# A change to a kernel

A Trainium2 kernel in raw Bass. Each change is traced through the code before it is run; then its result is given, and at the end why.

## The inputs

From the reference program:

~~~python
kernel_name = 'mk_seq_postln_d1_jaxref_r4_2e2900'
_drawn_inputs = setup_inputs
def setup_inputs(seed: int=0):
    np.random.seed(seed)
    _w = jnp.asarray
    def _L0_attn_setup():
        import jax, jax.numpy as jnp
        import numpy as np
        D_MODEL = 256
        N_HEADS = 16
        D_K = D_MODEL // N_HEADS
        D_V = D_MODEL // N_HEADS
        key = jax.random.key(seed)
        ks = jax.random.split(key, 9)
        B, S = (4, 512)
        s = 1.0 / np.sqrt(D_MODEL)
        return {'x': jax.random.normal(ks[0], (B, S, D_MODEL), dtype=jnp.float32), 'w_q': jax.random.uniform(ks[1], (D_MODEL, N_HEADS * D_K), jnp.float32, -s, s), 'b_q': jax.random.uniform(ks[2], (N_HEADS * D_K,), jnp.float32, -s, s), 'w_k': jax.random.uniform(ks[3], (D_MODEL, N_HEADS * D_K), jnp.float32, -s, s), 'b_k': jax.random.uniform(ks[4], (N_HEADS * D_K,), jnp.float32, -s, s), 'w_v': jax.random.uniform(ks[5], (D_MODEL, N_HEADS * D_V), jnp.float32, -s, s), 'b_v': jax.random.uniform(ks[6], (N_HEADS * D_V,), jnp.float32, -s, s), 'w_o': jax.random.uniform(ks[7], (N_HEADS * D_V, D_MODEL), jnp.float32, -s, s), 'b_o': jax.random.uniform(ks[8], (D_MODEL,), jnp.float32, -s, s)}
    _L0_attn_in = _L0_attn_setup()
    def _L0_ffn_setup():
        import jax, jax.numpy as jnp
        import numpy as np
        B, T, C, I, E = (4, 512, 256, 704, 7)
        def _swiglu(h, w1, w2, w3):
            return jax.nn.silu(h @ w1.T) * (h @ w3.T) @ w2.T
        key = jax.random.key(seed)
        ks = jax.random.split(key, 9)
        sc_c = 1.0 / np.sqrt(C)
        sc_i = 1.0 / np.sqrt(I)
        return {'x': jax.random.normal(ks[0], (B, T, C), jnp.float32), 'router_w': jax.random.normal(ks[1], (E, C), jnp.float32) * sc_c, 'routing_bias': jnp.zeros((E,), jnp.float32), 'sw1': jax.random.normal(ks[2], (I, C), jnp.float32) * sc_c, 'sw2': jax.random.normal(ks[3], (C, I), jnp.float32) * sc_i, 'sw3': jax.random.normal(ks[4], (I, C), jnp.float32) * sc_c, 'ew1': jax.random.normal(ks[5], (E, I, C), jnp.float32) * sc_c, 'ew2': jax.random.normal(ks[6], (E, C, I), jnp.float32) * sc_i, 'ew3': jax.random.normal(ks[7], (E, I, C), jnp.float32) * sc_c}
    _L0_ffn_in = _L0_ffn_setup()
    _d = {'L0_attn_x': _L0_attn_in['x'], 'L0_attn_w_q': _L0_attn_in['w_q'], 'L0_attn_b_q': _L0_attn_in['b_q'], 'L0_attn_w_k': _L0_attn_in['w_k'], 'L0_attn_b_k': _L0_attn_in['b_k'], 'L0_attn_w_v': _L0_attn_in['w_v'], 'L0_attn_b_v': _L0_attn_in['b_v'], 'L0_attn_w_o': _L0_attn_in['w_o'], 'L0_attn_b_o': _L0_attn_in['b_o'], 'L0_ffn_router_w': _L0_ffn_in['router_w'], 'L0_ffn_routing_bias': _L0_ffn_in['routing_bias'], 'L0_ffn_sw1': _L0_ffn_in['sw1'], 'L0_ffn_sw2': _L0_ffn_in['sw2'], 'L0_ffn_sw3': _L0_ffn_in['sw3'], 'L0_ffn_ew1': _L0_ffn_in['ew1'], 'L0_ffn_ew2': _L0_ffn_in['ew2'], 'L0_ffn_ew3': _L0_ffn_in['ew3']}
    _x0 = _d['L0_attn_x']
    _d['L0_attn_x'] = jax.random.normal(jax.random.fold_in(jax.random.key(seed), 1), (8, 512, 256), dtype=_x0.dtype)
    del _x0
    return _d
def setup_inputs(seed=0):
    import zlib
    import numpy as np
    out = dict(_drawn_inputs(seed))
    spreads = {'L0_ffn_routing_bias': (0.0, 0.1)}
    factors = {'L0_attn_b_q': 5.827, 'L0_attn_b_k': 8.0}
    for name, (base, spread) in spreads.items():
        noise = np.random.default_rng([zlib.crc32(name.encode()), seed]).standard_normal(out[name].shape)
        drawn = base * np.exp(spread * noise) if base else spread * noise
        out[name] = jnp.asarray(drawn.astype(out[name].dtype))
    for name, factor in factors.items():
        out[name] = (out[name] * factor).astype(out[name].dtype)
    return out
~~~

## The kernel

This version passes the check below. Parts that the changes do not touch are left out, as marked.

~~~python
from contextlib import ExitStack
import concourse.bass as bass
from concourse import mybir
ALU = mybir.AluOpType
ACT = mybir.ActivationFunctionType
AX_X = mybir.AxisListType.X
F32 = mybir.dt.float32
BF16 = mybir.dt.bfloat16
I32 = mybir.dt.int32
U32 = mybir.dt.uint32
P = 128
B, S, D = 8, 512, 256
H, DH = 16, 16
TOK = B * S
TT = TOK // P
NT = S // P
KD = D // P
QH = 4
NQ = H // QH
QUADS = B * NQ
I, E = 704, 7
NW = E + 1
UP = 2 * I
KI = -(-I // P)
LAST = I - (KI - 1) * P
UPW, DNW = KD * UP, KI * D
SLOT = UPW + DNW
PIECE = I // 2
RT = TT + E
SORTED = RT * P
SCALE = 0.25
EPS = 1e-5
MASKED = -1e30
K_PARTS = (0, 0, 1, 1, 0, 2)
Q_PARTS = (0, 1, 0, 1, 2, 0)
NP_ = len(K_PARTS)
SR = NP_ * DH
SM = SR + 3
def wait(eng, sem, count):
    if not isinstance(count, int) or count > 0:
        eng.wait_ge(sem, count)
def block_kernel(nc, x, w_qkv, b_qk, b_v, w_o, b_o, w_r, b_r, w_sets, out):
    with ExitStack() as ctx:
        def sb(name, shape, dt=F32):
            return ctx.enter_context(nc.sbuf_tensor(name, shape, dt))
        def sem(name):
            return ctx.enter_context(nc.semaphore(name))
        qk_parts = nc.dram_tensor("qk_parts", [2, 3, QUADS * QH * DH, S], BF16, kind="Internal").ap()
        rows_in = nc.dram_tensor("rows_in", [TOK + SORTED, D], F32, kind="Internal").ap()
        rows_out = nc.dram_tensor("rows_out", [TOK + SORTED, D], F32, kind="Internal").ap()
        weights = sb("weights", [P, NW * SLOT])
        res = sb("res", [P, TT, D])
        work = sb("work", [P, 6144])
        EARLY = 4
        place = [EARLY * SLOT]
        def carve(words):
            at = place[0]
            place[0] += words
            assert place[0] <= NW * SLOT
            return weights[:, at:at + words]
        v_all = carve(B * NT * D).rearrange("p (b n c) -> p b n c", b=B, n=NT)
# ... lines 62 to 69 left out
        q_st = [carve(QH * S // 2).bitcast(BF16).rearrange("p (h n) -> p h n", h=QH) for _ in range(NQ)]
        k_st = [carve(QH * S // 2).bitcast(BF16).rearrange("p (h n) -> p h n", h=QH) for _ in range(NQ)]
        place[0] = EARLY * SLOT
        RING = 4
# ... lines 74 to 78 left out
        x1 = [carve(D) for _ in range(RING)]
        x1T = [carve(D).rearrange("p (k n) -> p k n", k=KD) for _ in range(RING)]
        y_own = weights[:, 0:TT * D].rearrange("p (t c) -> p t c", t=TT)
        probs = work[:, 0:4096].rearrange("p (j h n) -> p j h n", j=2, h=QH)
        o_sb = work[:, 4096:4608]
        v_ext = [work[:, 4608 + 512 * i:5120 + 512 * i].rearrange("p (n h d) -> p n h d", n=NT, h=QH) for i in range(2)]
        f_x = [work[:, 256 * i:256 * (i + 1)] for i in range(2)]
        f_xT = [work[:, 512 + 256 * i:768 + 256 * i].rearrange("p (k n) -> p k n", k=KD) for i in range(2)]
        f_s = work[:, 1024:1024 + I]
# ... lines 88 to 91 left out
        ident_bf = sb("ident_bf", [P, P], BF16)
        zeros = sb("zeros", [P, D])
        ones = sb("ones", [P, P])
        mask_q = sb("mask_q", [P, P], BF16)
        mask_k = sb("mask_k", [P, P], BF16)
        before = sb("before", [P, P], BF16)
        ones_bf = sb("ones_bf", [P, P], BF16)
        bqk = sb("bqk", [P, 4])
# ... lines 100 to 102 left out
        wr = sb("wr", [P, KD, E])
        br = sb("br", [P, E])
        negmax = [sb(f"negmax{i}", [P, QH * NT]) for i in range(2)]
        m_rest = sb("m_rest", [P, QH * NT])
        m_parts = sb("m_parts", [P, P], BF16)
        m_rows = sb("m_rows", [3 * QH * NT, P], BF16)
        rden = sb("rden", [P, NT * QH])
# ... lines 110 to 113 left out
        TE = TT * E
# ... lines 115 to 128 left out
        ps = ctx.enter_context(nc.psum_tensor("ps", [P, 8, 512], F32))
        consts_in = sem("consts_in")
        wqkv_in = sem("wqkv_in")
        consts_made = sem("consts_made")
        pool_step = sem("pool_step")
        x_loaded = [sem(f"x_loaded{i}") for i in range(2)]
# ... lines 135 to 147 left out
        max_found = sem("max_found")
# ... lines 149 to 152 left out
        m_placed = sem("m_placed")
        scored = sem("scored")
        exped = sem("exped")
        v_ready = sem("v_ready")
        pv_done = sem("pv_done")
        o_copied = sem("o_copied")
        o_turned = sem("o_turned")
# ... lines 160 to 206 left out
        qk_rows = QH * DH
        qk_store = qk_parts.rearrange("w t r n -> w r t n")
        block = ctx.enter_context(nc.Block())
        U = 2 * NT
        STEPS = NQ * U
        M_TURN, S_LAG = 9, 12
        PV_LAG, O_COPY, O_TURN = S_LAG + 3, S_LAG + 10, S_LAG + 11
        def item(b, s, lag):
            d, n = divmod(s - lag, STEPS)
            if isinstance(b, int) and not 0 <= b + d < B:
                return None
            if lag == 0 and d < 0:
                return None
            return b + d, n
        CT = 8
        PROJ_LAG, NORM_LAG, STORE_LAG, X1_LAG, LOGIT_LAG = 1, 2, 3, 4, 5
        def tile_rounds(eng, body):
            def one(b):
                for s in range(CT):
                    def at(lag, b=b, s=s):
                        d, n = divmod(s - lag, CT)
                        if isinstance(b, int) and not 0 <= b + d < TT // CT:
                            return None
                        return (b + d) * CT + n, n, b + d
                    body(at)
# ... lines 232 to 235 left out
        FT = TT + RT
        UP_LAG, DOWN_LAG = 1, 2
        STEADY = 4
        def ffn_steps(eng, body, last_lag):
            def one(s, par, first):
                body(s, par, lambda lag: first - lag < TT)
# ... lines 242 to 254 left out
        def inside(s, lag):
            return not isinstance(s, int) or 0 <= s - lag < FT
        def final_rounds(eng, body):
            for r in range(RING):
                body(r, r, 0)
            with eng.Fori(1, TT // RING) as i:
                for r in range(RING):
                    body(RING * i + r, r, i)
        def rounds(eng, body):
            def one(b):
                for s in range(STEPS):
                    body(b, s)
            one(0)
            with eng.Fori(1, B) as b:
                one(b)
            one(B)
        @block.sync
        def _(sp):
            for dst, src in ((bqk, b_qk), (bv, b_v), (bo, b_o), (br, b_r)):
                sp.dma_start(dst[:], src).then_inc(consts_in, 16)
            sp.dma_start(wo[:], w_o).then_inc(consts_in, 16)
            sp.dma_start(wr[:], w_r).then_inc(consts_in, 16)
            sp.dma_start(wqkv, w_qkv).then_inc(wqkv_in, 16)
            sp.wait_ge(pool_step, 5)
            sp.dma_start(rows_in[TOK:TOK + SORTED].rearrange("(t p) c -> p t c", p=P),
                         zeros[:].unsqueeze(1).broadcast_to([P, RT, D])).then_inc(zero_rows, 16)
            def proj_batch(i, par):
                b = 2 * i + par
                wait(sp, x_turned, b - 1)
                sp.dma_start(x_in[par], x[bass.ds(b * NT, NT)].rearrange("n p c -> p n c")).then_inc(x_loaded[par], 16)
            def store_batch(b):
                for m in range(4):
                    sp.wait_ge(low_made, 4 * b + m + 1)
                    sp.dma_start(qk_store[m // 2, bass.ds((4 * b + 2 * (m % 2)) * qk_rows, P)],
                                 parts[m % 2]).then_inc(parts_stored[m % 2], 16)
# ... lines 290 to 298 left out
            def load_stack(b, q):
                wait(sp, scored, U * (NQ * b + q - NQ + 1))
                for t in range(NP_):
                    for side, st, which in ((0, q_st, Q_PARTS), (1, k_st, K_PARTS)):
                        src = qk_parts[side, which[t], bass.ds((NQ * b + q) * qk_rows, qk_rows)]
                        sp.dma_start(st[q][t * DH:(t + 1) * DH], src.rearrange("(h d) n -> d h n", h=QH)
                                     ).then_inc(stack_loaded[q], 16)
            def place_max(b, q):
                sp.wait_ge(m_copied, NQ * b + q + 1)
                sp.dma_start(q_st[q][SR:SM].rearrange("p h n -> p (h n)"), m_rows[:]).then_inc(m_placed, 16)
            for i in range(2):
                sp.wait_ge(parts_stored[i], 16 * 2 * B)
# ... lines 311 to 313 left out
            def stacks(b):
                for q in range(NQ):
                    if q < 2:
                        load_stack(b, q + 2)
                    elif not (isinstance(b, int) and b == B - 1):
                        load_stack(b + 1, q - 2)
                    place_max(b, q)
# ... lines 321 to 325 left out
            def residual(at):
                if t := at(0):
                    T, n, _ = t
                    wait(sp, xb_made, T - RING + 1)
                    sp.dma_start(x_res[n % RING], x[bass.ds(T, 1)].rearrange("o p c -> (o p) c")
                                 ).then_inc(x_res_in[n % RING], 16)
                if t := at(STORE_LAG):
                    T, n, _ = t
                    sp.wait_ge(x1_made, T + 1)
                    sp.dma_start(rows_in[bass.ds(T * P, P)], x1[n % RING]).then_inc(x1_stored[n % RING], 16)
# ... lines 336 to 338 left out
            def expert(s, par, shared):
                if inside(s, 0):
                    if isinstance(s, int) and s == TT:
                        sp.wait_ge(scattered, 16 * TT)
                    wait(sp, fx_turned, s - 1)
                    sp.dma_start(f_x[par], rows_in[bass.ds(s * P, P)]).then_inc(fx_loaded[par], 16)
                if inside(s, DOWN_LAG + 1):
                    t = s - DOWN_LAG - 1
                    sp.wait_ge(y_copied, t + 1)
                    sp.dma_start(rows_out[bass.ds(t * P, P)], f_y[1 - par]).then_inc(y_stored[1 - par], 16)
            ffn_steps(sp, expert, DOWN_LAG + 1)
            sp.wait_ge(h_turned, FT)
            def final(T, r, i):
                wait(sp, shared_added, T - RING + 1)
                sp.dma_start(x_res[r], rows_out[bass.ds(T * P, P)]).then_inc(ysh_in[r], 16)
            def final_store(T, r, i):
                sp.wait_ge(fin_made, T + 1)
                sp.dma_start(out[bass.ds(T * P, P)], x1[r]).then_inc(out_stored[r], 16)
            for r in range(RING):
                final(r, r, 0)
# ... lines 359 to 367 left out
        def _(pool):
            pool.memset(zeros[:], 0.0).then_inc(pool_step, 1)
            pool.memset(ones[:], 1.0).then_inc(pool_step, 1)
            pool.memset(ones_bf[:], 1.0).then_inc(pool_step, 1)
            pool.memset(m_parts[:], 0.0).then_inc(pool_step, 1)
            pool.memset(eps[:], EPS).then_inc(pool_step, 1)
            pool.wait_ge(pool_step, 5)
            z = zeros[:, 0:P]
            for dst in (ident, ident_bf):
                pool.affine_select(dst[:], z, [[-1, P]], ALU.not_equal, 1.0, 0, 1).then_inc(consts_made, 1)
            pool.affine_select(mask_q[:], z, [[-1, P]], ALU.is_ge, MASKED, 0, 1).then_inc(consts_made, 1)
            pool.affine_select(mask_k[:], z, [[1, P]], ALU.is_ge, MASKED, 0, -1).then_inc(consts_made, 1)
            pool.affine_select(before[:], ones[:], [[1, P]], ALU.is_gt, 0.0, 0, -1).then_inc(consts_made, 1)
            def middle(b):
                for m in range(4):
                    pool.wait_ge(rest_made, 4 * b + m + 1)
                    pool.tensor_tensor(parts[m % 2][:, 1], rest[m % 2], zeros[:, 0:1].broadcast_to([P, S]),
                                       ALU.add).then_inc(mid_made, 1)
            with pool.Fori(0, B) as b:
                middle(b)
            def attend(b):
                for q in range(NQ):
                    g = NQ * b + q
                    wait(pool, pv_done, NT * (g - 1) + 2 if not isinstance(g, int) or g > 1 else 0)
                    pool.wait_ge(v_kept, 2 * B)
                    pool.tensor_copy(v_ext[q % 2][:, :, :, 0:DH],
                                     v_all[:, bass.ds(b, 1), :, q * QH * DH:(q + 1) * QH * DH]
                                     .rearrange("p o n (h d) -> p (o n) h d", h=QH)).then_inc(v_ready, 1)
                    pool.wait_ge(max_found, U * (g + 1))
                    wait(pool, m_turned, g)
                    n = QH * NT
                    nm = negmax[q % 2]
                    none = zeros[:, 0:n]
                    pool.tensor_tensor(m_parts[:, 0:n], nm[:], none, ALU.add).then_inc(m_step, 1)
                    pool.wait_ge(m_step, 3 * g + 1)
                    pool.tensor_tensor(m_rest[:], nm[:], m_parts[:, 0:n], ALU.subtract).then_inc(m_step, 1)
                    pool.wait_ge(m_step, 3 * g + 2)
                    pool.tensor_tensor(m_parts[:, n:2 * n], m_rest[:], none, ALU.add).then_inc(m_step, 1)
                    pool.wait_ge(m_step, 3 * g + 3)
                    pool.tensor_tensor(m_parts[:, 2 * n:3 * n], m_rest[:], m_parts[:, n:2 * n],
                                       ALU.subtract).then_inc(m_split, 1)
            attend(0)
            with pool.Fori(1, B) as b:
                attend(b)
            pool.wait_ge(att_kept, QUADS)
            def residual(at):
                kept, new = at(STORE_LAG), at(0)
                if kept:
                    pool.wait_ge(x1_made, kept[0] + 1)
                if new:
                    T, n, b = new
                    r = n % RING
                    wait(pool, att_turned, T - RING + 1)
                    wait(pool, sum_made, T - RING + 1)
                    pool.wait_ge(x_res_in[r], 16 * (b * (CT // RING) + n // RING + 1))
                    pool.tensor_tensor(xb[r], x_res[r], bo[:], ALU.add).then_inc(xb_made, 1)
                    pool.tensor_copy(att_in[r], res[:, bass.ds(T, 1)].rearrange("p o c -> p (o c)")).then_inc(att_staged, 1)
                if kept:
                    T, n, _ = kept
                    pool.tensor_copy(res[:, bass.ds(T, 1)].rearrange("p o c -> p (o c)"), x1[n % RING]).then_inc(x1_kept, 1)
            tile_rounds(pool, residual)
            pool.iota(route[3], [[0, TT], [-1, E]], E + 1, 0, allow_small_or_imprecise_dtypes=True).then_inc(iotas_made, 1)
            pool.iota(step128, [[0, E], [P, TT]], 0, 0, allow_small_or_imprecise_dtypes=True).then_inc(iotas_made, 1)
            pool.iota(tile_no, [[1, RT], [0, E]], 0, 0, allow_small_or_imprecise_dtypes=True).then_inc(iotas_made, 1)
            pool.wait_ge(zero_rows, 16)
            pool.wait_ge(routed, 1)
# ... lines 434 to 443 left out
                                        ).then_inc(gathered[T % RING], 16)
        @block.scalar
        def _(act):
            for e in range(EARLY):
                act.dma_start(weights[:, e * SLOT:(e + 1) * SLOT], w_sets[e]).then_inc(w_loaded[0], 16)
            act.sem_inc(exped, 2)
            act.sem_inc(o_copied, 1)
            act.wait_ge(consts_in, 16 * 6)
            def project(i, par):
                b = 2 * i + par
                act.wait_ge(x_turned, b + 1)
                wait(act, v_projected, b - 1)
                for k in range(KD):
                    act.activation(xT[par][:, k], ps[:, k], ACT.Copy).then_inc(xT_copied, 1)
                for m in range(4):
                    n = 4 * b + m
                    act.wait_ge(qk_projected, n + 1)
                    wait(act, rest_made, n - 1)
                    act.activation(qk32[m % 2], ps[:, 2 + m], ACT.Identity, bias=bqk[:, m:m + 1]).then_inc(qk_read, 1)
                    if not isinstance(b, int) or n >= 2:
                        wait(act, parts_stored[m % 2], 16 * (2 * b + m // 2))
                    act.activation(parts[m % 2][:, 0], ps[:, 2 + m], ACT.Identity,
                                   bias=bqk[:, m:m + 1]).then_inc(qk_read, 1)
# ... lines 467 to 471 left out
            def step(b, s):
                if (t := item(b, s, O_COPY)) and t[1] % U == 0:
                    g = NQ * t[0] + t[1] // U
                    act.wait_ge(pv_done, NT * (g + 1) + 2)
                    act.wait_ge(o_turned, g + 1)
                    act.activation(o_sb, ps[:, 6], ACT.Copy).then_inc(o_copied, 1)
                if (t := item(b, s, S_LAG)):
                    g, u = NQ * t[0] + t[1] // U, t[1] % U
                    j, pair = u // 2, u % 2
                    act.wait_ge(scored, U * g + u + 1)
                    act.wait_ge(pv_done, NT * g + j + 1)
                    n = S - j * P
                    act.activation(probs[:, j % 2, 2 * pair:2 * pair + 2, 0:n],
                                   ps[:, 2 + 2 * (u % 2):4 + 2 * (u % 2), 0:n], ACT.Exp, scale=SCALE).then_inc(exped, 1)
                if (t := item(b, s, M_TURN)) and t[1] % U == 0:
                    g = NQ * t[0] + t[1] // U
                    act.wait_ge(m_turned, g + 1)
                    wait(act, m_placed, 16 * g)
                    n = 3 * QH * NT
                    act.activation(m_rows[:], ps[0:n, 7, 0:P // 2].bitcast(BF16), ACT.Copy).then_inc(m_copied, 1)
            rounds(act, step)
            def residual(at):
                if t := at(0):
                    T, n, _ = t
                    act.wait_ge(att_turned, T + 1)
                    act.activation(attT[n % RING], ps[:, n % 2, 0:D].rearrange("p (k n) -> p k n", k=KD), ACT.Copy
                                   ).then_inc(attT_copied, 1)
                if t := at(NORM_LAG):
                    T, n, _ = t
                    act.wait_ge(var_made, T + 1)
                    act.activation(std[n % RING][:], stats[n % RING][:, 7:8], ACT.Sqrt, bias=eps[:]).then_inc(std_made, 1)
                if t := at(X1_LAG):
                    T, n, _ = t
                    act.wait_ge(x1_turned, T + 1)
                    act.activation(x1T[n % RING], ps[:, 4 + n % 2, 0:D].rearrange("p (k n) -> p k n", k=KD), ACT.Copy
                                   ).then_inc(x1T_copied, 1)
# ... lines 508 to 541 left out
            def final(T, r, i):
                act.wait_ge(var_made, TT + T + 1)
                act.activation(std[r][:], stats[r][:, 7:8], ACT.Sqrt, bias=eps[:]).then_inc(std_made, 1)
            final_rounds(act, final)
        @block.vector
        def _(v):
            v.wait_ge(consts_in, 16 * 6)
            def project(b):
                for m in range(4):
                    n = 4 * b + m
                    v.wait_ge(qk_read, 2 * (n + 1))
                    wait(v, low_made, n - 1)
                    v.tensor_tensor(rest[m % 2], qk32[m % 2], parts[m % 2][:, 0], ALU.subtract).then_inc(rest_made, 1)
                    v.wait_ge(mid_made, n + 1)
                    v.tensor_tensor(parts[m % 2][:, 2], rest[m % 2], parts[m % 2][:, 1], ALU.subtract
                                    ).then_inc(low_made, 1)
                v.wait_ge(v_projected, b + 1)
                dst = v_all[:, bass.ds(b, 1)].rearrange("p o (a n) c -> p (o a) n c", a=2)
                for a in range(2):
                    v.tensor_tensor(dst[:, a], ps[:, 6 + a].rearrange("p (n c) -> p n c", n=2),
                                    bv[:].unsqueeze(1).broadcast_to([P, 2, D]), ALU.add).then_inc(v_kept, 1)
            project(0)
            with v.Fori(1, B) as b:
# ... lines 565 to 568 left out
            for q in range(NQ):
                v.memset(k_st[q][SR:SM], 1.0).then_inc(ones_rows, 1)
            for i in range(2):
                v.memset(v_ext[i][:, :, :, DH:2 * DH], 1.0).then_inc(ones_rows, 1)
            def step(b, s):
                if (t := item(b, s, 0)):
                    g, u = NQ * t[0] + t[1] // U, t[1] % U
                    i, pair = u // 2, u % 2
                    q = t[1] // U
                    v.wait_ge(max_scored, U * g + u + 1)
                    if u == 0:
                        wait(v, m_split, g - 1)
                    nm = negmax[q % 2][:].rearrange("p (h t) -> p h t", h=QH)
                    v.tensor_reduce(nm[:, 2 * pair:2 * pair + 2, i:i + 1], ps[:, 0:2, 0:(i + 1) * P], AX_X, ALU.max,
                                    negate=True).then_inc(max_found, 1)
                if (t := item(b, s, O_TURN + 1)) and t[1] % U == 0:
                    bb, q = t[0], t[1] // U
                    g = NQ * bb + q
                    v.wait_ge(o_turned, g + 2)
                    o = ps[:, 7].rearrange("p (t h d) -> p t h d", t=NT, h=QH)
                    v.reciprocal(rden[:].rearrange("p (t h) -> p t h", t=NT), o[:, :, :, DH]).then_inc(rden_made, 1)
                    v.wait_ge(rden_made, g + 1)
                    dst = res[:, bass.ds(NT * bb, NT), q * QH * DH:(q + 1) * QH * DH]
                    v.tensor_tensor(dst.rearrange("p t (h d) -> p t h d", h=QH), o[:, :, :, 0:DH],
                                    rden[:].rearrange("p (t h) -> p t h", t=NT).unsqueeze(3)
                                    .broadcast_to([P, NT, QH, DH]), ALU.mult).then_inc(att_kept, 1)
            rounds(v, step)
            v.wait_ge(consts_in, 16 * 6)
            def residual(at):
                new, old = at(PROJ_LAG), at(NORM_LAG)
                if old:
                    v.wait_ge(stats_made, old[0] + 1)
                if new:
                    T, n, _ = new
                    v.wait_ge(out_projected, T + 1)
                    v.wait_ge(xb_made, T + 1)
                    v.tensor_tensor(hid[n % RING], ps[:, 2 + n % 2, 0:D], xb[n % RING], ALU.add).then_inc(sum_made, 1)
                if old:
                    st = stats[old[1] % RING]
                    v.bn_aggr(st[:, 6:8], st[:, 0:6]).then_inc(var_made, 1)
                if new:
                    v.wait_ge(sum_made, T + 1)
                    v.bn_stats(stats[n % RING][:, 0:6], hid[n % RING]).then_inc(stats_made, 1)
                if old:
                    T, n, b = old
                    r = n % RING
                    v.wait_ge(std_made, T + 1)
                    v.reciprocal(rstd[r][:], std[r][:]).then_inc(rstd_made, 1)
                    v.wait_ge(rstd_made, T + 1)
                    wait(v, x1_turned, T - RING + 1)
                    wait(v, x1_kept, T - RING + 1)
                    wait(v, x1_stored[r], 16 * (b * (CT // RING) + n // RING))
                    v.tensor_scalar(x1[r], hid[r], stats[r][:, 6:7], rstd[r][:], ALU.subtract, ALU.mult
                                    ).then_inc(x1_made, 1)
            tile_rounds(v, residual)
            steps = [0]
            def link(ins):
                steps[0] += 1
                ins.then_inc(route_step, 1)
                v.wait_ge(route_step, steps[0])
            def over_e(c):
                return c.unsqueeze(2).broadcast_to([P, TT, E])
            def over_t(c):
                return c.unsqueeze(1).broadcast_to([P, TT, E])
# ... lines 633 to 682 left out
            def tile_of(a, T):
                return a[:, bass.ds(T, 1)].rearrange("p o c -> p (o c)")
            def normalize(T, r, i):
                v.wait_ge(std_made, TT + T + 1)
                v.reciprocal(rstd[r][:], std[r][:]).then_inc(rstd_made, 1)
                v.wait_ge(rstd_made, TT + T + 1)
                wait(v, out_stored[r], 16 * i)
                v.tensor_scalar(x1[r], hid[r], stats[r][:, 6:7], rstd[r][:], ALU.subtract, ALU.mult).then_inc(fin_made, 1)
# ... lines 691 to 710 left out
            normalize(TT - 1, RING - 1, TT // RING - 1)
        @block.tensor
        def _(pe):
            pe.sem_inc(pv_done, 2)
            pe.sem_inc(o_turned, 1)
            pe.wait_ge(consts_made, 5)
            pe.wait_ge(consts_in, 16 * 6)
            pe.wait_ge(wqkv_in, 16)
            def project(i, par):
                b = 2 * i + par
                pe.wait_ge(x_loaded[par], 16 * (i + 1))
                wait(pe, xT_copied, KD * b)
                for k in range(KD):
                    for n in range(NT):
                        mm = pe.transpose(ps[:, k, n * P:(n + 1) * P], x_in[par][:, n, k * P:(k + 1) * P], ident[:])
                mm.then_inc(x_turned, 1)
                pe.wait_ge(xT_copied, KD * (b + 1))
                for m in range(4):
                    wait(pe, qk_read, 2 * (4 * b + m - 3))
                    for k in range(KD):
                        mm = pe.matmul(ps[:, 2 + m], wqkv[:, k, m * P:(m + 1) * P], xT[par][:, k],
                                       start=k == 0, stop=k == KD - 1)
                    mm.then_inc(qk_projected, 1)
                wait(pe, v_kept, 2 * b)
                for n in range(NT):
                    for k in range(KD):
                        mm = pe.matmul(ps[:, 6 + n // 2, (n % 2) * D:(n % 2 + 1) * D], xT[par][:, k, n * P:(n + 1) * P],
                                       wqkv[:, k, 2 * D:3 * D], start=k == 0, stop=k == KD - 1)
                mm.then_inc(v_projected, 1)
            project(0, 0)
            project(0, 1)
# ... lines 742 to 745 left out
            pe.wait_ge(qk_read, 8 * B)
            pe.wait_ge(ones_rows, NQ + 2)
            def step(b, s):
                if (t := item(b, s, 0)):
                    g, q, u = NQ * t[0] + t[1] // U, t[1] // U, t[1] % U
                    i, pair = u // 2, u % 2
                    if u == 0:
                        pe.wait_ge(stack_loaded[q], 16 * 2 * NP_ * (t[0] + 1))
                    wait(pe, max_found, U * g + u)
                    n = (i + 1) * P
                    for a in range(2):
                        h = 2 * pair + a
                        pe.matmul(ps[:, a, 0:n], q_st[q][0:SR, h, i * P:n], k_st[q][0:SR, h, 0:n], start=True, stop=False)
                        mm = pe.matmul(ps[:, a, i * P:n], ident_bf[:], mask_q[:], start=False, stop=True)
                    mm.then_inc(max_scored, 1)
                if (t := item(b, s, S_LAG)):
                    g, q, u = NQ * t[0] + t[1] // U, t[1] // U, t[1] % U
                    j, pair = u // 2, u % 2
                    if u == 0:
                        pe.wait_ge(m_placed, 16 * (g + 1))
                    pe.wait_ge(exped, U * g + u + 1)
                    n = S - j * P
                    for a in range(2):
                        h = 2 * pair + a
                        dst = ps[:, 2 + 2 * (u % 2) + a]
                        pe.matmul(dst[:, 0:n], k_st[q][0:SM, h, j * P:(j + 1) * P], q_st[q][0:SM, h, j * P:S],
                                  start=True, stop=False)
                        mm = pe.matmul(dst[:, 0:P], ident_bf[:], mask_k[:], start=False, stop=True)
                    mm.then_inc(scored, 1)
                if (t := item(b, s, PV_LAG)) and t[1] % 2 == 0:
                    g, q, j = NQ * t[0] + t[1] // U, t[1] // U, t[1] % U // 2
                    pe.wait_ge(exped, U * g + 2 * j + 4)
                    if j == 0:
                        pe.wait_ge(v_ready, g + 1)
                        pe.wait_ge(o_copied, g + 1)
                    for h in range(QH):
                        mm = pe.matmul(ps[32 * h:32 * h + 32, 6, j * P:S], v_ext[q % 2][:, j, h],
                                       probs[:, j % 2, h, 0:S - j * P], start=j == 0, stop=j == NT - 1)
                    mm.then_inc(pv_done, 1)
                if (t := item(b, s, M_TURN)) and t[1] % U == 0:
                    g = NQ * t[0] + t[1] // U
                    pe.wait_ge(m_split, g + 1)
                    wait(pe, att_kept, g - 1)
                    pe.transpose(ps[:, 7, 0:P // 2].bitcast(BF16), m_parts[:], ident_bf[:]).then_inc(m_turned, 1)
                if (t := item(b, s, O_TURN)) and t[1] % U == 0:
                    g = NQ * t[0] + t[1] // U
                    pe.wait_ge(o_copied, g + 2)
                    wait(pe, att_kept, g)
                    pe.wait_ge(m_copied, min(g + 2, QUADS) if isinstance(g, int) else g + 2)
                    for n in range(NT):
                        mm = pe.transpose(ps[:, 7, n * P:(n + 1) * P], o_sb[:, n * P:(n + 1) * P], ident[:])
                    mm.then_inc(o_turned, 1)
            rounds(pe, step)
            pe.wait_ge(att_kept, QUADS)
            def residual(at):
                if t := at(0):
                    T, n, _ = t
                    pe.wait_ge(att_staged, T + 1)
                    wait(pe, attT_copied, T - 1)
                    for k in range(KD):
                        mm = pe.transpose(ps[:, n % 2, k * P:(k + 1) * P], att_in[n % RING][:, k * P:(k + 1) * P], ident[:])
                    mm.then_inc(att_turned, 1)
                if t := at(PROJ_LAG):
                    T, n, _ = t
                    pe.wait_ge(attT_copied, T + 1)
                    wait(pe, sum_made, T - 1)
                    for k in range(KD):
                        mm = pe.matmul(ps[:, 2 + n % 2, 0:D], attT[n % RING][:, k], wo[:, k], start=k == 0, stop=k == KD - 1)
                    mm.then_inc(out_projected, 1)
                if t := at(X1_LAG):
                    T, n, _ = t
                    pe.wait_ge(x1_made, T + 1)
                    wait(pe, x1T_copied, T - 1)
                    for k in range(KD):
                        mm = pe.transpose(ps[:, 4 + n % 2, k * P:(k + 1) * P], x1[n % RING][:, k * P:(k + 1) * P], ident[:])
                    mm.then_inc(x1_turned, 1)
                if t := at(LOGIT_LAG):
                    T, n, _ = t
                    pe.wait_ge(x1T_copied, T + 1)
                    for k in range(KD):
                        mm = pe.matmul(ps[:, 6, bass.ds(T * E, E)], x1T[n % RING][:, k], wr[:, k], start=k == 0, stop=k == KD - 1)
                    mm.then_inc(logits_made, 1)
            tile_rounds(pe, residual)
            def rank_tokens():
                pe.wait_ge(onehot_made, 1)
                pe.matmul(ps[:, 0, 0:TE], before[:], onehot_bf, start=True, stop=False)
                for T in range(TT - 1):
                    left = TT - 1 - T
                    pe.matmul(ps[:, 0, (T + 1) * E:TE].rearrange("p (t e) -> p t e", t=left), ones_bf[:],
                              onehot_bf[:, T * E:(T + 1) * E].unsqueeze(1).broadcast_to([P, left, E]),
                              start=False, stop=T == TT - 2)
                pe.matmul(ps[:, 1, 0:TE], ones_bf[:], onehot_bf, start=True, stop=True).then_inc(counted, 1)
# ... lines 838 to 886 left out
def kernel(**inputs):
# ... lines 888 to 892 left out
    def by_rows(w):
        return w.reshape(*w.shape[:-2], -1, P, w.shape[-1]).swapaxes(-3, -2)
    def on_all(t):
        return np.broadcast_to(t, (P, t.size))
# ... lines 897 to 917 left out
    for name, t in laid.items():
        arrays[f"in_{name}"] = np.ascontiguousarray(t)
        args[name] = nc.dram_tensor(f"in_{name}", t.shape, mb.dt.float32, kind="ExternalInput").ap()
    out = nc.dram_tensor("out_rows", (TOK, D), mb.dt.float32, kind="ExternalOutput").ap()
# ... lines 922 to 925 left out
~~~

## The check

Each version is built for the chip and then run in the instruction-level simulator with its race detector on. The run must end, and the outputs must be finite and agree with the reference within bounds. A version can fail by a data race, a semaphore race, a deadlock, NaN or inf, wrong values, a read of memory that it has not written, or a refusal by the build. The simulator fills memory that was never written with NaN and refuses most reads of bytes that still belong to an earlier tile. The race detector takes semaphore waits and drains, with what follows from them, as order. Queue order serves between TensorE's matmuls and transposes, except in the row-tile case below; on another engine it does not order a compute instruction's write after an earlier compute instruction's read, whatever the distance. It also counts as data races, when nothing orders them, two engines on one PSUM bank and 32-partition quadrant, reads included; two matmuls from different row tiles of one tiling mode into one bank and quadrant; and two Pool instructions in which different Q7 cores both read or both write the same 16 partitions, the cores being counted from each operand's start partition. A wait on an engine's compute instruction covers its earlier compute instructions. Most reads of SBUF or PSUM bytes last written under another tensor's name are refused, padding included.

## Change 1, to the kernel above

~~~diff
--- before.py
+++ after.py
@@ -50,7 +50,7 @@
         rows_out = nc.dram_tensor("rows_out", [TOK + SORTED, D], F32, kind="Internal").ap()
         weights = sb("weights", [P, NW * SLOT])
         res = sb("res", [P, TT, D])
-        work = sb("work", [P, 6144])
+        work = sb("work", [P, 6656])
         EARLY = 4
         place = [EARLY * SLOT]
         def carve(words):
@@ -79,9 +79,10 @@
         x1 = [carve(D) for _ in range(RING)]
         x1T = [carve(D).rearrange("p (k n) -> p k n", k=KD) for _ in range(RING)]
         y_own = weights[:, 0:TT * D].rearrange("p (t c) -> p t c", t=TT)
-        probs = work[:, 0:4096].rearrange("p (j h n) -> p j h n", j=2, h=QH)
-        o_sb = work[:, 4096:4608]
-        v_ext = [work[:, 4608 + 512 * i:5120 + 512 * i].rearrange("p (n h d) -> p n h d", n=NT, h=QH) for i in range(2)]
+        p_at = [QH * (j * S - P * j * (j - 1) // 2) for j in range(NT + 1)]
+        probs = [work[:, p_at[j]:p_at[j + 1]].rearrange("p (h n) -> p h n", h=QH) for j in range(NT)]
+        o_sb = work[:, 5120:5632]
+        v_ext = [work[:, 5632 + 512 * i:6144 + 512 * i].rearrange("p (n h d) -> p n h d", n=NT, h=QH) for i in range(2)]
         f_x = [work[:, 256 * i:256 * (i + 1)] for i in range(2)]
         f_xT = [work[:, 512 + 256 * i:768 + 256 * i].rearrange("p (k n) -> p k n", k=KD) for i in range(2)]
         f_s = work[:, 1024:1024 + I]
@@ -92,8 +93,9 @@
         ident_bf = sb("ident_bf", [P, P], BF16)
         zeros = sb("zeros", [P, D])
         ones = sb("ones", [P, P])
+        huge = sb("huge", [P, P])
         mask_q = sb("mask_q", [P, P], BF16)
-        mask_k = sb("mask_k", [P, P], BF16)
+        keep_k = sb("keep_k", [P, P])
         before = sb("before", [P, P], BF16)
         ones_bf = sb("ones_bf", [P, P], BF16)
         bqk = sb("bqk", [P, 4])
@@ -153,6 +155,7 @@
         m_placed = sem("m_placed")
         scored = sem("scored")
         exped = sem("exped")
+        masked = sem("masked")
         v_ready = sem("v_ready")
         pv_done = sem("pv_done")
         o_copied = sem("o_copied")
@@ -207,10 +210,15 @@
         qk_rows = QH * DH
         qk_store = qk_parts.rearrange("w t r n -> w r t n")
         block = ctx.enter_context(nc.Block())
-        U = 2 * NT
+        M_UNITS = [(i, h, n) for i in range(NT) for n in (2 if i < NT // 2 else 1,) for h in range(0, QH, n)]
+        S_UNITS = [(j, h, n) for j in range(NT) for n in (1 if j < NT // 2 else 2,) for h in range(0, QH, n)]
+        U = len(M_UNITS)
+        SLOTS = 3
         STEPS = NQ * U
-        M_TURN, S_LAG = 9, 12
-        PV_LAG, O_COPY, O_TURN = S_LAG + 3, S_LAG + 10, S_LAG + 11
+        assert STEPS % SLOTS == 0
+        S_LAST = {max(u for u in range(U) if S_UNITS[u][0] == j): j for j in range(NT)}
+        M_TURN, S_LAG = 17, 22
+        PV_LAG, O_COPY, O_TURN = S_LAG + 3, S_LAG + 15, S_LAG + 16
         def item(b, s, lag):
             d, n = divmod(s - lag, STEPS)
             if isinstance(b, int) and not 0 <= b + d < B:
@@ -275,7 +283,7 @@
             sp.dma_start(wo[:], w_o).then_inc(consts_in, 16)
             sp.dma_start(wr[:], w_r).then_inc(consts_in, 16)
             sp.dma_start(wqkv, w_qkv).then_inc(wqkv_in, 16)
-            sp.wait_ge(pool_step, 5)
+            sp.wait_ge(pool_step, 6)
             sp.dma_start(rows_in[TOK:TOK + SORTED].rearrange("(t p) c -> p t c", p=P),
                          zeros[:].unsqueeze(1).broadcast_to([P, RT, D])).then_inc(zero_rows, 16)
             def proj_batch(i, par):
@@ -371,12 +379,13 @@
             pool.memset(ones_bf[:], 1.0).then_inc(pool_step, 1)
             pool.memset(m_parts[:], 0.0).then_inc(pool_step, 1)
             pool.memset(eps[:], EPS).then_inc(pool_step, 1)
-            pool.wait_ge(pool_step, 5)
+            pool.memset(huge[:], -MASKED).then_inc(pool_step, 1)
+            pool.wait_ge(pool_step, 6)
             z = zeros[:, 0:P]
             for dst in (ident, ident_bf):
                 pool.affine_select(dst[:], z, [[-1, P]], ALU.not_equal, 1.0, 0, 1).then_inc(consts_made, 1)
             pool.affine_select(mask_q[:], z, [[-1, P]], ALU.is_ge, MASKED, 0, 1).then_inc(consts_made, 1)
-            pool.affine_select(mask_k[:], z, [[1, P]], ALU.is_ge, MASKED, 0, -1).then_inc(consts_made, 1)
+            pool.affine_select(keep_k[:], huge[:], [[1, P]], ALU.is_ge, 0.0, 0, -1).then_inc(consts_made, 1)
             pool.affine_select(before[:], ones[:], [[1, P]], ALU.is_gt, 0.0, 0, -1).then_inc(consts_made, 1)
             def middle(b):
                 for m in range(4):
@@ -385,14 +394,22 @@
                                        ALU.add).then_inc(mid_made, 1)
             with pool.Fori(0, B) as b:
                 middle(b)
-            def attend(b):
-                for q in range(NQ):
-                    g = NQ * b + q
-                    wait(pool, pv_done, NT * (g - 1) + 2 if not isinstance(g, int) or g > 1 else 0)
+            def attend(b, s):
+                if (t := item(b, s, 0)) and t[1] % U == 0:
+                    g, q = NQ * t[0] + t[1] // U, t[1] // U
+                    wait(pool, pv_done, NT * g if not isinstance(g, int) or g > 1 else 0)
                     pool.wait_ge(v_kept, 2 * B)
                     pool.tensor_copy(v_ext[q % 2][:, :, :, 0:DH],
-                                     v_all[:, bass.ds(b, 1), :, q * QH * DH:(q + 1) * QH * DH]
+                                     v_all[:, bass.ds(t[0], 1), :, q * QH * DH:(q + 1) * QH * DH]
                                      .rearrange("p o n (h d) -> p (o n) h d", h=QH)).then_inc(v_ready, 1)
+                if (t := item(b, s, S_LAG)) and t[1] % U in S_LAST:
+                    g, j = NQ * t[0] + t[1] // U, S_LAST[t[1] % U]
+                    pool.wait_ge(exped, U * g + t[1] % U + 1 + SLOTS)
+                    diagonal = probs[j][:, :, 0:P]
+                    pool.tensor_tensor(diagonal, diagonal, keep_k[:].unsqueeze(1).broadcast_to([P, QH, P]), ALU.min
+                                       ).then_inc(masked, 1)
+                if (t := item(b, s, U - 1)) and t[1] % U == 0:
+                    g, q = NQ * t[0] + t[1] // U, t[1] // U
                     pool.wait_ge(max_found, U * (g + 1))
                     wait(pool, m_turned, g)
                     n = QH * NT
@@ -406,9 +423,7 @@
                     pool.wait_ge(m_step, 3 * g + 3)
                     pool.tensor_tensor(m_parts[:, 2 * n:3 * n], m_rest[:], m_parts[:, n:2 * n],
                                        ALU.subtract).then_inc(m_split, 1)
-            attend(0)
-            with pool.Fori(1, B) as b:
-                attend(b)
+            rounds(pool, attend)
             pool.wait_ge(att_kept, QUADS)
             def residual(at):
                 kept, new = at(STORE_LAG), at(0)
@@ -444,11 +459,13 @@
                                         ).then_inc(gathered[T % RING], 16)
         @block.scalar
         def _(act):
+            act.sem_inc(exped, SLOTS)
+            act.sem_inc(o_copied, 1)
+            act.wait_ge(consts_in, 16 * 6)
+            for i in range(2):
+                act.wait_ge(x_loaded[i], 16)
             for e in range(EARLY):
                 act.dma_start(weights[:, e * SLOT:(e + 1) * SLOT], w_sets[e]).then_inc(w_loaded[0], 16)
-            act.sem_inc(exped, 2)
-            act.sem_inc(o_copied, 1)
-            act.wait_ge(consts_in, 16 * 6)
             def project(i, par):
                 b = 2 * i + par
                 act.wait_ge(x_turned, b + 1)
@@ -472,17 +489,17 @@
             def step(b, s):
                 if (t := item(b, s, O_COPY)) and t[1] % U == 0:
                     g = NQ * t[0] + t[1] // U
-                    act.wait_ge(pv_done, NT * (g + 1) + 2)
+                    act.wait_ge(pv_done, NT * (g + 2))
                     act.wait_ge(o_turned, g + 1)
                     act.activation(o_sb, ps[:, 6], ACT.Copy).then_inc(o_copied, 1)
                 if (t := item(b, s, S_LAG)):
                     g, u = NQ * t[0] + t[1] // U, t[1] % U
-                    j, pair = u // 2, u % 2
+                    j, h, n = S_UNITS[u]
+                    w = S - j * P
                     act.wait_ge(scored, U * g + u + 1)
                     act.wait_ge(pv_done, NT * g + j + 1)
-                    n = S - j * P
-                    act.activation(probs[:, j % 2, 2 * pair:2 * pair + 2, 0:n],
-                                   ps[:, 2 + 2 * (u % 2):4 + 2 * (u % 2), 0:n], ACT.Exp, scale=SCALE).then_inc(exped, 1)
+                    act.activation(probs[j][:, h:h + n], ps[:, 3 + t[1] % SLOTS, 0:n * w].rearrange("p (h n) -> p h n", h=n),
+                                   ACT.Exp, scale=SCALE).then_inc(exped, 1)
                 if (t := item(b, s, M_TURN)) and t[1] % U == 0:
                     g = NQ * t[0] + t[1] // U
                     act.wait_ge(m_turned, g + 1)
@@ -572,15 +589,15 @@
                 v.memset(v_ext[i][:, :, :, DH:2 * DH], 1.0).then_inc(ones_rows, 1)
             def step(b, s):
                 if (t := item(b, s, 0)):
-                    g, u = NQ * t[0] + t[1] // U, t[1] % U
-                    i, pair = u // 2, u % 2
-                    q = t[1] // U
+                    g, q, u = NQ * t[0] + t[1] // U, t[1] // U, t[1] % U
+                    i, h, n = M_UNITS[u]
+                    w = (i + 1) * P
                     v.wait_ge(max_scored, U * g + u + 1)
                     if u == 0:
                         wait(v, m_split, g - 1)
                     nm = negmax[q % 2][:].rearrange("p (h t) -> p h t", h=QH)
-                    v.tensor_reduce(nm[:, 2 * pair:2 * pair + 2, i:i + 1], ps[:, 0:2, 0:(i + 1) * P], AX_X, ALU.max,
-                                    negate=True).then_inc(max_found, 1)
+                    v.tensor_reduce(nm[:, h:h + n, i:i + 1], ps[:, t[1] % SLOTS, 0:n * w].rearrange("p (h n) -> p h n", h=n),
+                                    AX_X, ALU.max, negate=True).then_inc(max_found, 1)
                 if (t := item(b, s, O_TURN + 1)) and t[1] % U == 0:
                     bb, q = t[0], t[1] // U
                     g = NQ * bb + q
@@ -711,7 +728,7 @@
             normalize(TT - 1, RING - 1, TT // RING - 1)
         @block.tensor
         def _(pe):
-            pe.sem_inc(pv_done, 2)
+            pe.sem_inc(pv_done, NT)
             pe.sem_inc(o_turned, 1)
             pe.wait_ge(consts_made, 5)
             pe.wait_ge(consts_in, 16 * 6)
@@ -748,39 +765,37 @@
             def step(b, s):
                 if (t := item(b, s, 0)):
                     g, q, u = NQ * t[0] + t[1] // U, t[1] // U, t[1] % U
-                    i, pair = u // 2, u % 2
+                    i, h0, n = M_UNITS[u]
+                    w = (i + 1) * P
                     if u == 0:
                         pe.wait_ge(stack_loaded[q], 16 * 2 * NP_ * (t[0] + 1))
-                    wait(pe, max_found, U * g + u)
-                    n = (i + 1) * P
-                    for a in range(2):
-                        h = 2 * pair + a
-                        pe.matmul(ps[:, a, 0:n], q_st[q][0:SR, h, i * P:n], k_st[q][0:SR, h, 0:n], start=True, stop=False)
-                        mm = pe.matmul(ps[:, a, i * P:n], ident_bf[:], mask_q[:], start=False, stop=True)
+                    if not isinstance(g, int) or U * g + u >= SLOTS:
+                        pe.wait_ge(max_found, U * g + u + 1 - SLOTS)
+                    for a in range(n):
+                        dst = ps[:, t[1] % SLOTS, a * w:(a + 1) * w]
+                        pe.matmul(dst, q_st[q][0:SR, h0 + a, i * P:w], k_st[q][0:SR, h0 + a, 0:w], start=True, stop=False)
+                        mm = pe.matmul(dst[:, i * P:w], ident_bf[:], mask_q[:], start=False, stop=True)
                     mm.then_inc(max_scored, 1)
                 if (t := item(b, s, S_LAG)):
                     g, q, u = NQ * t[0] + t[1] // U, t[1] // U, t[1] % U
-                    j, pair = u // 2, u % 2
+                    j, h0, n = S_UNITS[u]
+                    w = S - j * P
                     if u == 0:
                         pe.wait_ge(m_placed, 16 * (g + 1))
                     pe.wait_ge(exped, U * g + u + 1)
-                    n = S - j * P
-                    for a in range(2):
-                        h = 2 * pair + a
-                        dst = ps[:, 2 + 2 * (u % 2) + a]
-                        pe.matmul(dst[:, 0:n], k_st[q][0:SM, h, j * P:(j + 1) * P], q_st[q][0:SM, h, j * P:S],
-                                  start=True, stop=False)
-                        mm = pe.matmul(dst[:, 0:P], ident_bf[:], mask_k[:], start=False, stop=True)
+                    for a in range(n):
+                        mm = pe.matmul(ps[:, 3 + t[1] % SLOTS, a * w:(a + 1) * w], k_st[q][0:SM, h0 + a, j * P:(j + 1) * P],
+                                       q_st[q][0:SM, h0 + a, j * P:S], start=True, stop=True)
                     mm.then_inc(scored, 1)
-                if (t := item(b, s, PV_LAG)) and t[1] % 2 == 0:
-                    g, q, j = NQ * t[0] + t[1] // U, t[1] // U, t[1] % U // 2
-                    pe.wait_ge(exped, U * g + 2 * j + 4)
+                if (t := item(b, s, PV_LAG)) and t[1] % U in S_LAST:
+                    g, q, j = NQ * t[0] + t[1] // U, t[1] // U, S_LAST[t[1] % U]
+                    pe.wait_ge(masked, NT * g + j + 1)
                     if j == 0:
                         pe.wait_ge(v_ready, g + 1)
                         pe.wait_ge(o_copied, g + 1)
                     for h in range(QH):
                         mm = pe.matmul(ps[32 * h:32 * h + 32, 6, j * P:S], v_ext[q % 2][:, j, h],
-                                       probs[:, j % 2, h, 0:S - j * P], start=j == 0, stop=j == NT - 1)
+                                       probs[j][:, h], start=j == 0, stop=j == NT - 1)
                     mm.then_inc(pv_done, 1)
                 if (t := item(b, s, M_TURN)) and t[1] % U == 0:
                     g = NQ * t[0] + t[1] // U
~~~

### Trace

1. The diff, hunk by hunk.
   - `work` grows from 6144 to 6656 words. `probs` becomes a list of NT views, and `o_sb` and `v_ext` move up.
   - New SBUF `huge` and `keep_k` (F32) appear; `mask_k` goes. New semaphore `masked`.
   - `M_UNITS`, `S_UNITS`, `U`, `SLOTS`, `S_LAST` and the lags change.
   - SP waits `pool_step` 6; Pool adds a memset of `huge` and selects `keep_k`.
   - Pool's `attend` becomes a per-step body under `rounds`: v copy at lag 0, diagonal min at `S_LAG`, split at lag U-1.
   - ScalarE: the early weight DMAs move after waits on `x_loaded`; `exped` starts at SLOTS; the `o_copied` wait is recast; exp reads banks 3 to 5.
   - VectorE: the max reads banks 0 to 2.
   - TensorE: `pv_done` starts at NT; one bank per unit; the K-side mask matmul is removed; PV waits on `masked`.

2. Constants by hand. S=512, P=128, so NT=4; QH=4, NQ=4. `M_UNITS`: i=0,1 give n=2, two units each; i=2,3 give n=1, four units each. U=12. `S_UNITS`: j=0,1 give four units each, j=2,3 give two each, also 12. STEPS=48, a multiple of 3. Largest footprints are 2*256 and 1*512 columns, so each unit fits one 512-word bank. `S_LAST` = {3:0, 7:1, 9:2, 11:3}.

3. Views. `p_at` = 0, 4*512=2048, 4*(1024-128)=3584, 4*(1536-384)=4608, 4*(2048-768)=5120. Widths divided by 4 are 512, 384, 256, 128, equal to S-jP. `o_sb` occupies 5120 to 5632 and the two `v_ext` end at 6656. No overlap. Growth is 2048+512+256 bytes per partition; declarations are left out, so the total cannot be formed.

4. Constants on Pool. There are now six memsets and both waits ask for 6. `keep_k` selects `huge` where column minus partition is at least 0, else 0.0: query not before key keeps 1e30, otherwise 0. Five `consts_made` increments remain, matching TensorE's 5. All operands are in SBUF, legal for Pool. The min then zeroes future keys and passes the rest.

5. Does the ScalarE DMA move stall anything? It waits for `x_loaded[0]` and `[1]` at 16. Batches 0 and 1 wait `x_turned` at -1 and 0, which `wait` skips, so the loads do not depend on ScalarE. SP reaches them after `pool_step` 6, which Pool supplies unaided. It closes there.

6. M path, PSUM. Unit N uses bank N%3 (48 is a multiple of 3, so the index survives batches). TensorE waits `max_found` N+1-3, i.e. the reader of unit N-3, the same bank. Unit 3 waits for 1. VectorE waits `max_scored` N+1. Each group starts its own accumulation and ends it before the next opens in that bank, so clearing the bank's bits at the second head's start loses no live sum.

7. S path. `exped` begins at 3; TensorE unit N waits N+1, so N-2 exps, the last being unit N-3, same bank. ScalarE waits `scored` N+1. Exp of quad g, tile j waits `pv_done` 4g+j+1; with the initial 4, that is PV (g-1, j) complete, the last reader of `probs[j]`. For g=0 the waits are 1 to 4, all met by the initial value.

8. Diagonal min. Pool waits `exped` 12g+u+1+3, which is exp u complete and, being ScalarE's completion, covers the earlier heads of tile j. PV waits `masked` 4g+j+1. Data order is sound, but Pool is now both upstream of PV and a waiter on `pv_done`. Can its queue order be satisfied?

9. Pool's queue in `attend(0, s)`, taken step by step:
   - s=0: n=0, g=0, copy v; no `pv_done` wait because g is not above 1.
   - s=11: split of g=0, needs `max_found` 12, supplied by steps 0 to 11 of TensorE and VectorE.
   - s=12: copy for g=1, no wait.
   - s=22: `S_LAG` gives n=0, not in `S_LAST`.
   - s=23: n=1 is not in `S_LAST`; split of g=1 needs `max_found` 24 and `m_turned` 1. TensorE turns g=0 at step 17.
   - s=24: n=24, g=2. `wait(pool, pv_done, NT * g if not isinstance(g, int) or g > 1 else 0)` asks for 8.
   - s=25: `S_LAG` gives n=3, the first diagonal min, the first `masked` increment.

10. Who brings `pv_done` to 8? `pe.sem_inc(pv_done, NT)` gives 4. The other four are PV of g=0, j=0..3, at TensorE steps 25+3=28, 32, 34 and 36. The first of them has `pe.wait_ge(masked, NT * g + j + 1)`, i.e. `masked` at 1. The only printed increment of `masked` is Pool's min, queued at s=25 behind the s=24 wait. So Pool holds at `pv_done` 8 with 4 present, and TensorE holds at `masked` 1 with 0 present.

11. Could the order within a step or another branch release this? `rounds` calls `one(0)` with s ascending, and all four mins of g=0 (s=25, 29, 31, 33) come after s=24. The wait is on Pool's own stream and nothing later on it can pass. No other engine's printed code increments either semaphore. In the old code the count was similarly strict (`NT*(g-1)+2` over an initial 2, also four PVs at g=2), yet PV then waited only on `exped`, `v_ready` and `o_copied`; v copies of g=0 and 1 were already issued. The new edge through `masked` closes the cycle.

12. Do the other engines reach that point? TensorE step 22 needs `m_placed` 16: `m_split` 1 (Pool s=11), transpose at 17, ScalarE copy at 17, SP `place_max`. For q=0 SP first does `load_stack(0, 2)`, whose `scored` bound is 12*(2-4+1), negative, so skipped. TensorE then goes through step 27. At 24 M unit 24 needs `stack_loaded[2]`, supplied by that load. At 28 it blocks on `masked`. Nothing printed fails sooner by certainty.

13. Remaining places, briefly. `o_copied` at O_COPY waits `pv_done` 4(g+2), all PVs of g; consistent with the new initial value. O_TURN and VectorE's `att_kept` pairing keep their counts. Split of g waits `m_turned` g before rewriting `m_parts`, unchanged.

14. Weighing. PSUM ring, views, masks and counts hold up. The cycle between Pool's v copy for g=2 and its own later diagonal min for g=0 is met in the first batch, on every schedule. The unformed SBUF total is only a small alternative. The forecast is a hang in the attention rounds.

Verdict before the run: it deadlocks (chance of passing: 3 in 100).

### Result

The version was refused by the build.

~~~text
AssertionError: tensor_tensor on nc.gpsimd: min with in0 dt.float32, in1 dt.float32 and out dt.float32 has no Pool-engine datapath: with a floating-point out the Pool engine runs only pow, or add, subtract and mult on floating-point inputs (neuron-cc: NCC_IBIR766 "the Pool engine only supports pow/add/subtract/mult for float TensorTensor", or NCC_IXCG966 / NCC_IXCG083 when in0 is a 32- or 64-bit integer); use nc.vector.tensor_tensor
  line 426, in _: rounds(pool, attend)
  line 275, in rounds: one(0)
  line 274, in one: body(b, s)
  line 409, in attend: pool.tensor_tensor(diagonal, diagonal, keep_k[:].unsqueeze(1).broadcast_to([P, QH, P]), ALU.min
~~~

## Trying a fix

The message names line 409 in attend: Pool's tensor_tensor on the diagonal uses min on float32 inputs with a float32 output, and Pool accepts only pow, add, subtract and mult there. The change introduced this `ALU.min`. Both operands are SBUF views, but that does not supply the missing operation. The other printed Pool tensor_tensor lines use add or subtract. This repair keeps a finite cap before PV, with `masked` counted once per tile. VectorE has min. Moving the block there also cuts the cycle of steps 9 to 11: Pool's v copy for g=2 waits for `pv_done` 8 ahead of Pool's own first min. Multiplying by a 0/1 mask on Pool would leave that cycle and turn an overflowing future exponential into NaN.

~~~diff
--- before.py
+++ after.py
@@ -403,10 +403,4 @@
                                      v_all[:, bass.ds(t[0], 1), :, q * QH * DH:(q + 1) * QH * DH]
                                      .rearrange("p o n (h d) -> p (o n) h d", h=QH)).then_inc(v_ready, 1)
-                if (t := item(b, s, S_LAG)) and t[1] % U in S_LAST:
-                    g, j = NQ * t[0] + t[1] // U, S_LAST[t[1] % U]
-                    pool.wait_ge(exped, U * g + t[1] % U + 1 + SLOTS)
-                    diagonal = probs[j][:, :, 0:P]
-                    pool.tensor_tensor(diagonal, diagonal, keep_k[:].unsqueeze(1).broadcast_to([P, QH, P]), ALU.min
-                                       ).then_inc(masked, 1)
                 if (t := item(b, s, U - 1)) and t[1] % U == 0:
                     g, q = NQ * t[0] + t[1] // U, t[1] // U
@@ -599,4 +593,10 @@
                     v.tensor_reduce(nm[:, h:h + n, i:i + 1], ps[:, t[1] % SLOTS, 0:n * w].rearrange("p (h n) -> p h n", h=n),
                                     AX_X, ALU.max, negate=True).then_inc(max_found, 1)
+                if (t := item(b, s, S_LAG)) and t[1] % U in S_LAST:
+                    g, j = NQ * t[0] + t[1] // U, S_LAST[t[1] % U]
+                    v.wait_ge(exped, U * g + t[1] % U + 1 + SLOTS)
+                    diagonal = probs[j][:, :, 0:P]
+                    v.tensor_tensor(diagonal, diagonal, keep_k[:].unsqueeze(1).broadcast_to([P, QH, P]), ALU.min
+                                    ).then_inc(masked, 1)
                 if (t := item(b, s, O_TURN + 1)) and t[1] % U == 0:
                     bb, q = t[0], t[1] // U
~~~

VectorE runs the min at `S_LAG`, after same-step scores and exponentials, three steps before PV. Its `exped` wait covers the whole tile, and `max_scored` already orders `keep_k` through TensorE's `consts_made` wait. Pool's g=2 copy can wait for step 36's PV, because its next split is needed only at step 41. Counts are unchanged. Left-out buffer reuse and later phases remain the main risk, since the build never ran the checks. Chance of passing: 85 in 100.

The patched version passed the check.

The pass confirms that the build takes the float32 min on VectorE, and that the attention rounds end with data and semaphores in order; the patched version was not run on a chip. The patch cures the fault. It gives up Pool as the place of the min, which now shares VectorE's in-order queue with the max reductions. The cycle was recounted but never run, so the pass shows only its absence. Neither is an overflow shown for these inputs.

## Why change 1 failed

An engine runs only the operations it has for the given dtypes, and the rule here comes from the message: a Pool `tensor_tensor` with a floating-point output has pow, add, subtract and mult. `keep_k` takes the default F32 of `sb` and `diagonal` is a view of float32 `work`, so the min falls outside them. Before the change the future keys were masked by the `mask_k` matmul on TensorE, and Pool needed no min.

The refusal comes while the program is being traced, at the first diagonal item of `one(0)`, step 25 (22 + 3). No semaphore count or order of events takes part.

A second fault lay behind it by the code, though no run showed it: a wait must not stand in its engine's queue ahead of an instruction on which the awaited count depends. On VectorE the min stands behind no wait that depends on it.

On a chip. The build refuses this version, so no program exists and nothing reaches a chip.

The trace in hindsight. Step 4 went wrong. It wrote "All operands are in SBUF, legal for Pool" and "The min then zeroes future keys", which checks the memory and the arithmetic but never whether Pool has `ALU.min` for float32. Step 8 examined only the order of the same instruction. Every Pool `tensor_tensor` in the earlier kernel's printed lines uses `ALU.add` or `ALU.subtract`, so min was new among the printed operations of that engine and called for a check.

Step 12's "Nothing printed fails sooner by certainty" is therefore false. Step 14 repeats the error: it counts the masks among what "hold up", although the build refuses the mask instruction, and it forecasts a hang in a program that is never built.

The cycle of steps 9 to 11 recounts correctly, though it was not run. The patched version leaves Pool's copy at step 24 and takes the first `masked` increment out of Pool's queue. VectorE makes the four for g=0 at its steps 25, 29, 31 and 33, TensorE's PVs follow at 28 to 36, and Pool's wait for 8 is then met.

To carry over. When a change gives a Pool `tensor_tensor` an operation or a dtype that the kernel has not used there, check the operation together with the operand dtypes before tracing semaphores. With a floating-point output, the build accepts only pow, or add, subtract and mult on floating-point inputs; min is refused.
